# A change to a kernel

A Trainium2 kernel in raw Bass. Each change is traced through the code before it is run; then its result is given, and at the end why.

## The inputs

From the reference program:

~~~python
kernel_name = 'mk_gnn_preln_d2_gnn_r8_c65a3f'
~~~

The reference program's inputs, by name, type and shape:

~~~text
x: float32 [12500, 128]
src: int32 [212500]
dst: int32 [212500]
edge_attr_128: float32 [212500, 128]
L0_gnn_W: float32 [128, 128]
L0_gnn_a: float32 [4, 64]
L1_gnn_W_weight: float32 [384, 128]
L1_gnn_b_weight: float32 [128]
L1_gnn_W_gate: float32 [384, 128]
L1_gnn_b_gate: float32 [128]
~~~

## The kernel

This version passes the check below. Parts that the changes do not touch are left out, as marked.

~~~python
from contextlib import ExitStack
import concourse.bass as bass
from concourse import mybir
P = 128
F = 128
HEADS, HD = 4, 32
J = 8
GE = J * P
U = 4
C = 4
PN = 125
NT = C * PN
TW = F + HEADS
YW = 2 * F + 8
XU = 4
B = 32
# ... lines 17 to 20 left out
H = P // 2
# ... lines 22 to 29 left out
def gnn_kernel(nc, x, src, dst, edge_attr, W, a, W_weight, b_weight, W_gate, b_gate, out):
    N, E = x.shape[0], src.shape[0]
    G = -(-E // (GE * U)) * U
    PAD = N + P
    PAD_SRC = -(-N // P) * P
    FULL, REST = E // GE, E % GE
    CH = [(k, min(P, G - k)) for k in range(0, G, P)]
    PADDED = [k for k, (g0, n) in enumerate(CH) if g0 + n > FULL]
    T = N // NT
    WINDOWS = -(-N // P)
    GU = G // U
# ... lines 41 to 47 stand in the diff
        def sb(name, shape, dt=F32):
            return ctx.enter_context(nc.sbuf_tensor(name, shape, dt))
        def sem(name):
            return ctx.enter_context(nc.semaphore(name))
        def sems(name, n):
            return [sem(f"{name}{i}") for i in range(n)]
# ... lines 54 to 57 left out
        x1 = dram("x1", [N + P, F])
        late = dram("late", [N + P, F])
# ... lines 60 to 69 left out
        ident = sb("ident", [P, P])
        ident_b = sb("ident_b", [P, P], BF16)
        before_b = sb("before_b", [P, 4, P], BF16)
# ... lines 73 to 75 left out
        zeros = sb("zeros", [P, 2 * F])
# ... lines 77 to 79 left out
        less_three = sb("less_three", [P, 1])
        tail = sb("tail", [P, 4, YW])
        w0 = sb("w0", [P, F])
        a_diag = sb("a_diag", [P, 2 * HEADS])
        w0t = sb("w0t", [P, TW + HEADS])
        w_nodes = sb("w_nodes", [P, 4 * F])
        w_edge = sb("w_edge", [P, 2 * F])
        bias_row = sb("bias_row", [1, 2 * F])
        bias = sb("bias", [P, 2 * F])
# ... lines 89 to 108 left out
        win_src_i = sb("win_src_i", [P, KH], I32)
        run0 = sb("run0", [P, B], I32)
# ... lines 111 to 118 stand in the diff
        stats = sb("stats", [P, XU, C, 6])
        mv = sb("mv", [P, XU, C, 2])
        std = sb("std", [P, XU, C])
        rstd = sb("rstd", [P, XU, C])
        xn = sb("xn", [P, XU, C, F])
        ht = sb("ht", [P, 2, NT])
# ... lines 125 to 129 left out
        nodes_w = sb("nodes_w", [P, U, 2 * F])
        ea = sb("ea", [P, U, J * F])
        gat = sb("gat", [P, U, J * TW])
        rows = sb("rows", [P, U, J, YW])
# ... lines 134 to 138 left out
        lin = sb("lin", [P, J, HEADS])
        to_edge = sb("to_edge", [P, 2, GE])
        to_node = sb("to_node", [P, 2, GE])
# ... lines 142 to 148 stand in the diff
        iota_m_ps = ps[:, 5, P + J * HEADS:P + J * HEADS + 2 * B]
        att = ps[:, 5, P:P + J * HEADS].rearrange("p (j h) -> p j h", j=J)
        tp = ps[:, 6, :]
        hot_r = hot[:].rearrange("p t (r b j) -> p t r b j", r=4, b=B)
        hot_j = hot[:].rearrange("p t (j r b) -> p t j r b", j=J, r=4)
        to_edge_b = to_edge[:, 0, :].bitcast(BF16)[:, 0:GE]
# ... lines 155 to 164 stand in the diff
                "p (s e) -> p s e", s=2)
        def prep_real(k, s):
            return ea[:, 2 * k + s, :]
        diag = to_edge[:, 0, 0:4 * P].rearrange("p (c n) -> p c n", c=4)
        same = to_edge[:, 1, 0:2 * P].rearrange("p (h n) -> p h n", h=2)
# ... lines 170 to 173 left out
        consts, weights, w_ps, w_sb = sem("consts"), sem("weights"), sem("w_ps"), sem("w_sb")
        edges_in = sem("edges_in")
        prep_dve, prep_diag, prep_ps = sem("prep_dve"), sem("prep_diag"), sem("prep_ps")
        real_up, turned, idx_up = sem("real_up"), sem("turned"), sem("idx_up")
        hist_hot, hist_ps, hist_up, total_ps = sem("hist_hot"), sem("hist_ps"), sem("hist_up"), sem("total_ps")
        first_up, first_ps = sem("first_up"), sem("first_ps")
        counted_up, counted_ps = sem("counted_up"), sem("counted_ps")
        windows_known = sem("windows_known")
        tails = sem("tails")
        x_in = sems("x_in", XU)
        x_stored, t_stored = sems("x_stored", XU), sems("t_stored", XU)
# ... lines 185 to 189 left out
        past_waits = sem("past_waits")
        pass_dve = sems("pass_dve", 3)
        pass_go, pass_done = sems("pass_go", 3), sems("pass_done", 3)
        rel_up, rel_b_up = sems("rel_up", 2), sems("rel_b_up", 2)
        spread_up, to_edge_up = sems("spread_up", 2), sems("to_edge_up", 2)
        slot_up, msgs0, expanded = sem("slot_up"), sem("msgs0"), sem("expanded")
        gathered, sdw_in = sems("gathered", U), sems("sdw_in", U)
        dve0, to_node0 = sem("dve0"), sem("to_node0")
        acc_up, copied0 = sem("acc_up"), sem("copied0")
        x1_in, x1_st = sem("x1_in"), sem("x1_st")
        hot_up, turned_ps, turned_sb = sem("hot_up"), sem("turned_ps"), sem("turned_sb")
        counts_ps = sem("counts_ps")
        run_dve, digits_up = sem("run_dve"), sem("digits_up")
        equal_ps, earlier_up, places_ps, picked_up, pos_up = (
            sem("equal_ps"), sem("earlier_up"), sem("places_ps"), sem("picked_up"), sem("pos_up"))
        ea_in, bw_in = sems("ea_in", U), sems("bw_in", U)
        ea_tp, ea_t, z1_up, part_up = sem("ea_tp"), sem("ea_t"), sem("z1_up"), sem("part_up")
        dve1, sidx_up = sem("dve1"), sem("sidx_up")
        placed = sems("placed", U)
        all_placed = sem("all_placed")
        rows_in, aw_in = sems("rows_in", U), sems("aw_in", U)
# ... lines 211 to 217 stand in the diff
        def node_rows(table, t):
            return table[bass.ds(t * NT, NT), :].rearrange("(p c) f -> p (c f)", c=C)
        LAST, LC = 10, N // PN // 10
        flat_rows = rows[:].rearrange("p s j f -> p (s j f)")
        flat_ea = ea[:].rearrange("p s f -> p (s f)")
# ... lines 223 to 228 left out
        def slot_rounds(s, layer):
            return layer * (T // XU + (1 if s == 0 else 0))
        block = ctx.enter_context(nc.Block())
        @block.sync
        def _(sp):
            sp.wait_ge(consts, N_PADS)
# ... lines 235 to 257 stand in the diff
                if layer == 0:
                    sp.wait_ge(x_stored[s], 16 * (i + 1))
                else:
                    sp.wait_ge(node_xn, T + t - XU + 1)
                sp.dma_start(xt[0:PN, s].rearrange("p c f -> p (c f)"),
                             node_rows(x1 if layer else x, t)).then_inc(x_in[s], 16)
            def nodes(layer):
                with sp.Fori(0, T // XU) as i:
                    for s in range(XU):
                        load_nodes(layer, XU * i + s, i, s)
                load_nodes(layer, T - 1, T // XU, 0)
                sp.wait_ge(nodes_done, layer + 1)
# ... lines 270 to 283 stand in the diff
                        first = window_start(U * i + s)
                        sp.dma_start(sdw[:, s, :], score_dst[bass.ds(first, P), :]).then_inc(sdw_in[s], 16)
                sp.sem_inc(pass_done[0], 1)
            sp.wait_ge(pass_done[0], 2 * passes + 1)
            sp.sem_inc(past_waits, 1)
            nodes(1)
            def load_edges(g, s, n):
# ... lines 291 to 293 left out
                last = whole + (P // 2 if n == GE else 1)
                rows_of = edge_attr[bass.ds(g * GE, n), :] if n else None
                if whole:
                    sp.dma_start(ea[0:whole, s, :], rows_of[0:whole * J, :].rearrange(
                        "(p j) f -> p (j f)", j=J)).then_inc(ea_in[s], 16)
                else:
                    sp.sem_inc(ea_in[s], 16)
# ... lines 301 to 305 left out
            def load_part(turn, g, s, n):
                sp.wait_ge(z1_up, 4 * (U * turn + s + 1))
                sp.sem_inc(past_waits, 1)
                first = window_start(g)
# ... lines 310 to 326 left out
            with sp.Fori(0, passes2) as w:
                sp.wait_ge(pass_go[2], w + 1)
                sp.sem_inc(past_waits, 1)
                with sp.Fori(0, GU) as i:
                    for s in range(U):
                        sp.wait_ge(pre_up, 4 * (U * (w * GU + i) + s + 1))
                        load_rows(U * i + s, s)
                        for side in range(2):
                            first = sp.value_load(win_src_i[0:1, bass.ds(2 * (U * i + s) + side, 1)], min_val=0, max_val=N)
# ... lines 336 to 352 left out
        def _(pool):
# ... lines 354 to 459 left out
            passes = pool.value_load(passes_i[0:1, 0, 2:3], min_val=1, max_val=WINDOWS)
# ... lines 461 to 473 left out
            with pool.Fori(0, passes) as w:
                with pool.Fori(0, GU) as i:
                    turn = pool.snap(w * GU + i)
                    for s in range(U):
                        q = U * turn + s
                        pool.wait_ge(sidx_up, q + 1)
                        for j in range(J):
                            if j % 2 == 0:
                                pool.wait_ge(part_up, 4 * q + j // 2 + 5)
                                pool.sem_inc(past_waits, 1)
                            nc.gpsimd.indirect_dma_start(
                                out=parts, out_offset=bass.IndirectOffsetOnAxis(ap=sidx[:, s, j:j + 1], axis=0),
                                in_=rows[:, s, j, :], in_offset=None,
                                bounds_check=(G + 1) * GE - 1, oob_is_err=True,
                            ).then_inc(placed[s], 16)
            for s in range(U):
# ... lines 490 to 496 stand in the diff
                with pool.Fori(0, GU) as i:
# ... lines 498 to 511 stand in the diff
            pe.wait_ge(consts, N_CONST)
            pe.wait_ge(weights, N_WEIGHT)
            pe.transpose(ps[:, 0, 0:F], w0[:], ident[:])
            pe.matmul(ps[:, 1, 0:2 * HEADS], w0[:], a_diag[:], start=True, stop=True)
            pe.matmul(ps[:, 2, 0:2 * F], ones[0:1, :], bias_row[:], start=True, stop=True).then_inc(w_ps, 1)
            pe.wait_ge(prep_diag, 1)
            for c in range(4):
                mmi = pe.matmul(ps[:, 4 + c // 2, (c % 2) * P:(c % 2) * P + P], ones[:], diag[:, c, :],
                                start=True, stop=True)
            mmi.then_inc(prep_ps, 1)
            pe.wait_ge(w_sb, 3)
            pe.wait_ge(windows_known, 1)
            for k, (g0, n) in enumerate(CH):
                for s in range(2):
                    pe.wait_ge(real_up, 2 * k + s + 1)
                    for j in range(J):
                        mmi = pe.transpose(ps[:, 4 * k + 2 * s + j // 4, (j % 4) * P:(j % 4) * P + n],
                                           prep_real(k, s)[0:n, j * P:(j + 1) * P], ident[0:n, 0:n])
                    mmi.then_inc(turned, 1)
# ... lines 531 to 533 left out
            with pe.Fori(0, GU) as i:
                for s in range(U):
                    pe.wait_ge(hist_hot, U * i + s + 1)
                    for h in range(2):
                        mmi = pe.matmul(ps[:, 0, 2 * F * h:2 * F * (h + 1)],
                                        hot_r[:, s % 2, 0, B // 2 * h:B // 2 * (h + 1), :].rearrange("p b u -> p (b u)"),
                                        hot_r[:, s % 2, 2].rearrange("p b u -> p (b u)"), start=False, stop=False,
                                        skip_group_check=True)
# ... lines 542 to 544 left out
            for h in range(2):
                mmi = pe.matmul(ps[:, 1, 0:B], same[:, h, :], hist[:, h, :], start=(h == 0), stop=(h == 1))
# ... lines 547 to 553 left out
            def node_turned(layer, t, s):
# ... lines 555 to 558 left out
                for c in range(C):
                    mmi = pe.transpose(tp[:, c * PN:(c + 1) * PN], xn[0:PN, s, c, :], ident[0:PN, 0:PN])
                mmi.then_inc(node_tp, 1)
            def node_products(layer, t, s):
# ... lines 563 to 567 left out
                for c in range(C):
# ... lines 569 to 571 left out
                    mmi = pe.matmul(ps[0:PN, c, 0:width], ht[:, s % 2, c * PN:(c + 1) * PN], wt[:, 0:width],
                                    start=True, stop=True)
                    if layer == 1 and c % 2 == 1:
                        mmi.then_inc(half_up, 1)
                if layer == 0:
                    mmi.then_inc(node_ps, 1)
# ... lines 578 to 584 left out
            def spread_rel(phase, f):
                pe.wait_ge(rel_b_up[phase], f)
                for j in range(J):
                    mmi = pe.matmul(spread[:, j // 4, (j % 4) * P:(j % 4 + 1) * P],
                                    rel_b[:, j:j + 1].to_broadcast([P, P]), ident_b[:], start=True, stop=True)
                mmi.then_inc(spread_up[phase], 1)
            nodes(0)
            pe.wait_ge(node_out, T + 1)
            passes = pe.value_load(passes_i[0:1, 0, 2:3], min_val=1, max_val=WINDOWS)
            def find_places(s, q):
# ... lines 595 to 611 stand in the diff
                pe.wait_ge(to_node0, q + 1)
                pe.wait_ge(copied0, q + 2)
                pe.wait_ge(msgs0, q + 1)
                out_ps = ps[:, 4, 0:F]
                for j in range(J):
                    mmi = pe.matmul(out_ps, to_node[:, s % 2, j * P:(j + 1) * P],
                                    msg[:, s % 2, j * F:(j + 1) * F], start=(j == 0), stop=(j == J - 1))
                mmi.then_inc(acc_up, 1)
            def match_keys(s, q):
                pe.wait_ge(turned_sb, 2 * q + 2)
                for h in range(2):
# ... lines 623 to 639 stand in the diff
                    for k in range(3):
                        mmi = pe.matmul(ps[:, 6, j * HEADS:(j + 1) * HEADS], to_edge_b[:, j * P:(j + 1) * P],
                                        sdw[:, s, k * HEADS:(k + 1) * HEADS], start=(k == 0), stop=(k == 2))
                mmi.then_inc(expanded, 1)
                spread_rel(0, q + w + 2)
                if s > 0 or not first:
                    match_keys((s - 1) % U, q - 1)
            with pe.Fori(0, passes) as w:
                spread_rel(0, w * G + w + 1)
                for s in range(U):
                    by_dst_step(s, w * G + s, w * GU, w, True)
                with pe.Fori(0, GU - 1) as i:
                    turn = pe.snap(w * GU + i + 1)
                    for s in range(U):
# ... lines 654 to 663 stand in the diff
                find_places(U - 1, q - 1)
# ... lines 665 to 698 stand in the diff
                for u in range(J // 2):
                    mmi = pe.transpose(ps[:, s % 2, u * P:(u + 1) * P], by_src[:, s, u].rearrange("p a n -> p (a n)"),
                                       ident[:])
                mmi.then_inc(to_edge_ps, 1)
            def add_sources(s, q, turn):
                pe.wait_ge(to_edge2, q + 1)
                pe.wait_ge(aw_in[s], 32 * (turn + 1))
                for u in range(J // 2):
                    if u % 2 == 0:
                        pe.wait_ge(pre_up, 4 * (U - 1) + 4 * q + u + 2)
                    for a in range(2):
                        mmi = pe.matmul(ps[:, 4 + 2 * a + u // 2, (u % 2) * 2 * F:(u % 2 + 1) * 2 * F],
                                        to_edge[a * H:(a + 1) * H, s % 2, u * P:(u + 1) * P],
                                        nodes_w[a * H:(a + 1) * H, s, :], start=True, stop=True)
                        if u % 2 == 1:
                            mmi.then_inc(z2_up, 1)
            def sum_rows(s, q):
                pe.wait_ge(copied2, 2 * q + 2)
                for u in range(J // 2):
                    if u % 2 == 0:
                        pe.wait_ge(m_up, 2 * q + u // 2 + 5)
                    for a in range(2):
                        at = (u // 2 * 4 + 2 * a + u % 2) * F
                        mmi = pe.matmul(ps[a * H:(a + 1) * H, 2 + a, 0:F], by_src[:, s, u, a, :],
                                        msg[:, s % 2, at:at + F], start=(u == 0), stop=(u == J // 2 - 1))
                mmi.then_inc(sum_up, 1)
# ... lines 725 to 730 left out
            with pe.Fori(0, passes2) as w:
                for s in range(U):
                    by_src_step(s, w * G + s, w * GU, True)
                with pe.Fori(0, GU - 1) as i:
                    turn = pe.snap(w * GU + i + 1)
                    for s in range(U):
                        by_src_step(s, U * turn + s, turn, False)
                add_sources(U - 1, w * G + G - 1, w * GU + GU - 1)
                for s in range(1, U):
# ... lines 740 to 750 stand in the diff
            act.sem_inc(node_out, 1)
            act.sem_inc(a_second, 2)
            act.sem_inc(ea_t, 2)
            act.sem_inc(part_up, 4)
            act.wait_ge(consts, N_CONST)
            def root(n, s):
                act.wait_ge(node_var, n + 1)
                nc.scalar.activation(std[0:PN, s, :], mv[0:PN, s, :, 1], ACT.Sqrt,
                                     bias=eps[0:PN, :]).then_inc(node_std, 1)
            def relu_out(layer, t, s):
                act.wait_ge(node_tp, t + layer * T + 1)
                nc.scalar.activation(ht[:, s % 2], tp[:, 0:NT], ACT.Relu).then_inc(node_ht, 1)
            def outs(layer, t, i, s):
                act.wait_ge(t_stored[s], 32 * (i + slot_rounds(s, layer) + 1))
                if layer == 0:
# ... lines 766 to 768 left out
                    nc.scalar.activation(sd_rest[0:PN, s], ps[0:PN, 0:C, TW:TW + HEADS], ACT.Copy).then_inc(node_out, 1)
# ... lines 770 to 794 left out
            passes = act.value_load(passes_i[0:1, 0, 2:3], min_val=1, max_val=WINDOWS)
            with act.Fori(0, passes) as w:
                act.wait_ge(pass_go[0], w + 1)
                act.sem_inc(past_waits, 1)
                with act.Fori(0, GU) as i:
                    turn = act.snap(w * GU + i)
                    for s in range(U):
                        q = U * turn + s
                        act.sem_inc(past_waits, 1)
# ... lines 804 to 810 stand in the diff
                        act.dma_start(x1w[:], x1[bass.ds(first, P), :]).then_inc(x1_in, 16)
                        for h in range(2):
                            act.wait_ge(equal_ps, 2 * q + h + 1)
                            nc.scalar.activation(earlier[:, 4 * h:4 * h + 4, :].rearrange("p j e -> p (j e)"),
                                                 ps[:, 2 + h, :], ACT.Relu, bias=less_three[:]).then_inc(earlier_up, 1)
                        act.wait_ge(copied0, q + 3)
                        act.dma_start(x1[bass.ds(first, P), :], x1o[:]).then_inc(x1_st, 16)
# ... lines 818 to 837 stand in the diff
                act.wait_ge(z2_up, 4 * q + 4)
                nc.scalar.activation(to_edge[:, s % 2, 0:512], ps[:, s % 2, :], ACT.Copy).then_inc(to_edge2, 1)
# ... lines 840 to 843 left out
                                         ACT.Sigmoid).then_inc(acts, 1)
            def evict_sums(s, q):
# ... lines 846 to 852 stand in the diff
                if s > 0 or not first:
                    gate((s - 1) % U, q - 1)
                if s >= 3 or not first:
                    evict_sums((s - 3) % U, q - 3)
            with act.Fori(0, passes2) as w:
                act.wait_ge(pass_go[2], w + 1)
                act.sem_inc(past_waits, 1)
# ... lines 860 to 869 left out
            act.sem_inc(past_waits, 1)
            for k in range(LAST):
                if k >= 6:
                    act.wait_ge(both_added, k - 5)
                act.dma_start(sums_b(k), last_rows(late, k)).then_inc(late_in[k % 6], 16)
        @block.vector
        def _(dve):
            dve.sem_inc(expanded, U)
            dve.sem_inc(picked_up, 2)
            dve.sem_inc(digits_up, 1)
            dve.sem_inc(z1_up, 4 * U)
            dve.sem_inc(pre_up, 4 * U)
# ... lines 882 to 888 stand in the diff
            step = [0]
            def link(ins):
# ... lines 891 to 897 stand in the diff
                    link(nc.vector.tensor_copy(prep_real(k, s).rearrange("g (j p) -> g p j", j=J),
                                               prep_int(k)[:, s, :].rearrange("g (p j) -> g p j", j=J)))
                    dve.sem_inc(real_up, 1)
                e = prep_int(k)[0:n, 1, :]
                link(nc.vector.tensor_reduce(ends[0:n, k:k + 1], e, AX.X, ALU.min))
                link(nc.vector.scalar_tensor_tensor(prep_tmp[0:n], e, float(N), e, ALU.is_lt, ALU.mult))
# ... lines 904 to 911 left out
            nc.vector.tensor_copy(w0t[:, F:TW + HEADS], ps[:, 1, 0:2 * HEADS]).then_inc(w_sb, 1)
            nc.vector.tensor_copy(bias[:], ps[:, 2, 0:2 * F]).then_inc(w_sb, 1)
# ... lines 914 to 937 left out
            link(nc.vector.tensor_scalar(low, src_i[:, 0:G, :], 4, B - 1, ALU.arith_shift_right, ALU.bitwise_and))
            link(nc.vector.tensor_copy(key[:, 0:G, 1, :], low))
# ... lines 940 to 946 stand in the diff
            def one_hot_once(s, g):
                return nc.vector.tensor_tensor(
                    hot_r[:, s % 2, 0:4:2], iota_b[:, 0:2], key[:, bass.ds(g, 1), :, :].rearrange(
                        "p g d j -> p (g d) j").unsqueeze(2).to_broadcast([P, 2, B, J]), ALU.is_equal)
            dve.sem_inc(hist_ps, 2)
            with dve.Fori(0, GU) as i:
# ... lines 953 to 974 left out
            at, d = 1, 1
            while d < B:
                link(nc.vector.tensor_copy(total[:, 3 - at, 0:d], total[:, at, 0:d]))
                link(nc.vector.tensor_tensor(total[:, 3 - at, d:B], total[:, at, d:B], total[:, at, 0:B - d], ALU.add))
                at, d = 3 - at, 2 * d
# ... lines 980 to 1060 left out
            def windows(phase, w, done):
                to, to_i, at, step = (win_src, win_src_i, start_src, H) if phase == 2 else (win, win_i, start, P)
# ... lines 1063 to 1069 left out
            def relative(phase, ids, g, s):
                nc.vector.tensor_scalar(rel_b[:], ids, win[:, bass.ds(g, 1)], None, ALU.subtract).then_inc(
                    rel_b_up[phase], 1)
                nc.vector.tensor_scalar(rel[:, s % U, :], ids, win[:, bass.ds(g, 1)], None, ALU.subtract).then_inc(
# ... lines 1074 to 1081 left out
            def dst_of(g):
                return dstf[:, bass.ds(g, 1), :].rearrange("p g j -> p (g j)")
# ... lines 1084 to 1086 left out
            link(nc.vector.tensor_copy(iota_m_ps, iota_m[:, 0:2].rearrange("p r n -> p (r n)")))
            def next_gather(s, g):
                nc.vector.tensor_copy(sidx[:, s, :], src_i[:, bass.ds(g, 1), :].rearrange(
# ... lines 1090 to 1096 stand in the diff
            def split_run(s, q, w):
                dve.wait_ge(run_dve, 3 * q + w + 1)
                nc.vector.tensor_tensor(run[:, 1:J + 1, :], ps[:, 7, 0:J * B].rearrange("p (j b) -> p j b", j=J),
                                        run[:, 0:1, :].to_broadcast([P, J, B]), ALU.add).then_inc(run_dve, 1)
                dve.wait_ge(run_dve, 3 * q + w + 2)
                nc.vector.tensor_tensor(run_parts[:], run[:, 0:J, :], masks[:].unsqueeze(1).to_broadcast([P, J, B]),
                                        ALU.bitwise_and).then_inc(run_dve, 1)
                dve.wait_ge(run_dve, 3 * q + w + 3)
                nc.vector.tensor_scalar(digits[:, s % 2], run_parts[:], middle[:], None, ALU.subtract).then_inc(
                    digits_up, 1)
                nc.vector.tensor_copy(run[:, 0, :], run[:, J, :]).then_inc(run_dve, 1)
            def messages(s, q, turn):
                row = gat[:, s, :].rearrange("p (j f) -> p j f", j=J)
                dve.wait_ge(expanded, U + q + 1)
                dve.wait_ge(gathered[s], 16 * J * (turn + 1))
                nc.vector.tensor_tensor(lin[:], ps[:, 6, 0:J * HEADS].rearrange(
                    "p (j h) -> p j h", j=J), row[:, :, F:TW], ALU.add).then_inc(dve0, 1)
                dve.wait_ge(dve0, 2 * q + 1)
                nc.vector.scalar_tensor_tensor(att, lin[:], SLOPE, lin[:], ALU.mult, ALU.max).then_inc(dve0, 1)
                dve.wait_ge(dve0, 2 * q + 2)
                nc.vector.tensor_tensor(
                    msg[:, s % 2, :].rearrange("p (j h d) -> p j h d", j=J, h=HEADS),
                    row[:, :, 0:F].rearrange("p j (h d) -> p j h d", h=HEADS),
                    att.unsqueeze(3).to_broadcast([P, J, HEADS, HD]), ALU.mult).then_inc(msgs0, 1)
            def add_sums(q):
                dve.wait_ge(acc_up, q + 1)
                dve.wait_ge(x1_in, 16 * (q + 1))
                nc.vector.tensor_tensor(x1o[:], ps[:, 4, 0:F], x1w[:], ALU.add).then_inc(copied0, 1)
            def by_dst_step(s, q, g, turn, w, first):
                f = q + w
                last = s > 0 or not first
# ... lines 1128 to 1131 left out
                dve.wait_ge(spread_up[0], f + 1)
                by_node(to_edge_b).then_inc(to_edge_up[0], 1)
# ... lines 1134 to 1146 stand in the diff
                windows(0, w, 2 * w + 1)
                nc.vector.tensor_copy(run[:, 0, :], run0[:]).then_inc(run_dve, 1)
# ... lines 1149 to 1153 left out
                with dve.Fori(0, GU - 1) as i:
                    turn = dve.snap(w * GU + i + 1)
                    for s in range(U):
                        by_dst_step(s, U * turn + s, U * i + U + s, turn, w, False)
                q = w * G + G
                messages(U - 1, q - 1, w * GU + GU - 1)
# ... lines 1160 to 1167 stand in the diff
                dve.wait_ge(spread_up[0], (w + 1) * (G + 1))
            nodes(1)
            link(nc.vector.tensor_copy(start[:], base[:]))
            dve.wait_ge(nodes_done, 2)
            link(nc.vector.memset(rows[:, :, :, 2 * F + 1:YW], 0.0))
            with dve.Fori(0, passes) as w:
# ... lines 1174 to 1176 left out
                by_node(to_edge[:, 0, :]).then_inc(to_edge_up[1], 1)
                with dve.Fori(0, GU) as i:
                    turn = dve.snap(w * GU + i)
                    for s in range(U):
# ... lines 1181 to 1183 left out
                        at = rel[:, s, :]
                        dve.wait_ge(rel_up[1], f + 1)
                        nc.vector.tensor_scalar(above[:], at, 0.0, None, ALU.is_ge).then_inc(dve1, 1)
# ... lines 1187 to 1279 left out
~~~

## The check

Each version is built for the chip and then run in the instruction-level simulator with its race detector on. The run must end, and the outputs must be finite and agree with the reference within bounds. A version can fail by a data race, a semaphore race, a deadlock, NaN or inf, wrong values, a read of memory that it has not written, or a refusal by the build. The simulator fills memory that was never written with NaN and refuses most reads of bytes that still belong to an earlier tile.

## Change 1, to the kernel above

~~~diff
--- before.py
+++ after.py
@@ -41,7 +41,8 @@
     GC = G + U
     TAIL = (G + 1) * GE - E
     KH = 2 * G + 2
-    assert N % (10 * PN) == 0 and N % NT == 0 and T % XU == 1 and T // XU >= 2
+    ZERO = -(-N // GU // 2) * 2
+    assert N % (10 * PN) == 0 and N <= ZERO * GU <= N + P and ZERO <= 2 * P and N % NT == 0 and T % XU == 1 and T // XU >= 2
     assert GU >= 2 and FULL >= G - U and len(CH) == 2
     assert PAD_SRC < N + P and PAD_SRC < B * B * NODES_IN_BUCKET and (G + 1) * GE <= 2 * MIDDLE and TAIL % 4 == 0 and TAIL // 4 <= 4 * P and TAIL // 4 % 4 and U == 4
     with ExitStack() as ctx:
@@ -111,8 +112,8 @@
         run = sb("run", [P, J + 1, B], I32)
         run_parts = sb("run_parts", [P, J, B], I32)
         digits = sb("digits", [P, 2, J, B], BF16)
-        hot = sb("hot", [P, 2, 4 * B * J], BF16)
-        hot_t = sb("hot_t", [P, J, P], BF16)
+        hot = sb("hot", [P, U, 4 * B * J], BF16)
+        hot_t = sb("hot_t", [P, 2, J, P], BF16)
         earlier = sb("earlier", [P, J, P], BF16)
         picked = sb("picked", [P, J, B])
         xt = sb("xt", [P, XU, C, F])
@@ -142,7 +143,6 @@
         msg = sb("msg", [P, 2, GE])
         x1w = sb("x1w", [P, F])
         x1o = sb("x1o", [P, F])
-        eat = sb("eat", [P, 2, 4 * P])
         ps = ctx.enter_context(nc.psum_tensor("ps", [P, 8, 512], F32))
         spread = ps[:, 0:2, :]
         iota_ps = ps[:, 5, 0:P]
@@ -155,10 +155,11 @@
         ab = rows[:].rearrange("p s j f -> p s (j f)")[:, :, 0:2 * C * 2 * F].rearrange(
             "p s (h c f) -> p s h c f", h=2, c=C)
         flat_gat = gat[:].rearrange("p s f -> p (s f)")
+        eat = flat_gat[:, 0:4 * 4 * P].rearrange("p (r h n) -> p r h n", r=2, h=2)
         pre = flat_gat[:, 0:2 * J * 2 * F].rearrange("p (r j f) -> p r j f", r=2, j=J)
         sig = ea[:, 0:2, :].rearrange("p r (j f) -> p r j f", j=J)
         by_src = to_node[:].rearrange("p r n -> p (r n)").rearrange("p (s u a n) -> p s u a n", s=U, u=J // 2, a=2)
-        sums = [x1o, x1w]
+        sums = [xn[:, k, 0, :] for k in range(4)]
         HALVES = ((0, 0), (0, 1), (1, 0), (1, 1))
         def prep_int(k):
             return rows[:, k].rearrange("p j f -> p (j f)")[:, 0:2 * GE].bitcast(I32).rearrange(
@@ -211,7 +212,7 @@
         rel2_up, to_node2, to_edge_ps, to_edge2 = sem("rel2_up"), sem("to_node2"), sem("to_edge_ps"), sem("to_edge2")
         z2_up, pre_up, acts, m_up = sem("z2_up"), sem("pre_up"), sem("acts"), sem("m_up")
         sum_up, copied2 = sem("sum_up"), sem("copied2")
-        zeroed, added, sums_added = sem("zeroed"), sem("added"), sem("sums_added")
+        zeroed, added, sums_added = sem("zeroed"), sems("added", 2), sem("sums_added")
         both_in, late_in, out_st, both_added = sems("both_in", 6), sems("late_in", 6), sems("out_st", 6), sem("both_added")
         N_PADS, N_CONST = 1 + 2 * len(PADDED), 30 + 2 * len(PADDED)
         N_WEIGHT = 16 * (1 + 2 * HEADS + 6 + 2)
@@ -235,23 +236,22 @@
             for k, (g0, n) in enumerate(CH):
                 full = max(0, min(n, FULL - g0))
                 for s, arr in enumerate((src, dst)):
-                    even = full // 16 * 16
-                    sp.dma_start(prep_int(k)[0:even, s, :], arr[g0 * GE:(g0 + even) * GE].rearrange(
+                    sp.dma_start(prep_int(k)[0:full, s, :], arr[g0 * GE:(g0 + full) * GE].rearrange(
                         "(g e) -> g e", e=GE)).then_inc(edges_in, 16)
-                    if even < full:
-                        sp.dma_start(prep_int(k)[even:full, s, :], arr[(g0 + even) * GE:(g0 + full) * GE].rearrange(
-                            "(g e) -> g e", e=GE)).then_inc(edges_in, 16)
-                    else:
-                        sp.sem_inc(edges_in, 16)
                     if REST and g0 <= FULL < g0 + n:
                         sp.dma_start(prep_int(k)[full:full + 1, s, 0:REST],
                                      arr[FULL * GE:E].rearrange("(g e) -> g e", g=1)).then_inc(edges_in, 16)
                     else:
                         sp.sem_inc(edges_in, 16)
+            sp.dma_start(w0[:], W).then_inc(weights, 16)
             for h in range(HEADS):
                 for i in range(2):
                     sp.dma_start(a_diag[h * HD:(h + 1) * HD, i * HEADS + h:i * HEADS + h + 1],
                                  a[h:h + 1, i * HD:(i + 1) * HD].rearrange("o d -> d o")).then_inc(weights, 16)
+            for i, w in enumerate((W_weight, W_gate)):
+                sp.dma_start(w_nodes[:, i * F:(i + 1) * F], w[0:F, :]).then_inc(weights, 16)
+                sp.dma_start(w_nodes[:, (2 + i) * F:(3 + i) * F], w[F:2 * F, :]).then_inc(weights, 16)
+                sp.dma_start(w_edge[:, i * F:(i + 1) * F], w[2 * F:3 * F, :]).then_inc(weights, 16)
             for i, b in enumerate((b_weight, b_gate)):
                 sp.dma_start(bias_row[:, i * F:(i + 1) * F], b.rearrange("(o f) -> o f", o=1)).then_inc(weights, 16)
             def load_nodes(layer, t, i, s):
@@ -270,14 +270,13 @@
             def window_start(g):
                 return sp.value_load(win_i[0:1, bass.ds(g, 1)], min_val=0, max_val=N)
             nodes(0)
-            sp.dma_start(late[0:N, :].rearrange("(p c) f -> p c f", p=PN),
-                         zeros[0:PN, 0:F].unsqueeze(1).to_broadcast([PN, N // PN, F])).then_inc(zeroed, 16)
-            sp.dma_start(late[N:N + P, :], zeros[:, 0:F]).then_inc(zeroed, 16)
             passes = sp.value_load(passes_i[0:1, 0, 2:3], min_val=1, max_val=WINDOWS)
             with sp.Fori(0, passes) as w:
                 sp.wait_ge(pass_go[0], w + 1)
                 sp.sem_inc(past_waits, 1)
                 with sp.Fori(0, GU) as i:
+                    sp.dma_start(late[bass.ds(i * ZERO, ZERO), :].rearrange("(p c) f -> p (c f)", c=2),
+                                 zeros[0:ZERO // 2, :]).then_inc(zeroed, 16)
                     for s in range(U):
                         sp.wait_ge(expanded, U * (w * GU + i) + s + 1)
                         sp.sem_inc(past_waits, 1)
@@ -490,7 +489,10 @@
                 pool.wait_ge(placed[s], 16 * J * GU * passes + 32)
             pool.sem_inc(all_placed, 1)
             passes2 = pool.value_load(passes_i[0:1, 1, 2:3], min_val=1, max_val=2 * WINDOWS)
-            pool.wait_ge(zeroed, 32)
+            pool.wait_ge(zeroed, 16 * GU * passes)
+            pool.sem_inc(past_waits, 1)
+            for a in range(2):
+                pool.dma_start(late[N + a * H:N + (a + 1) * H, :], zeros[0:H, 0:F]).then_inc(added[a], 16)
             with pool.Fori(0, passes2) as w:
                 pool.wait_ge(pass_go[2], w + 1)
                 pool.sem_inc(past_waits, 1)
@@ -498,14 +500,17 @@
                     turn = pool.snap(w * GU + i)
                     for s in range(U):
                         q = U * turn + s
+                        first = [pool.value_load(win_src_i[0:1, bass.ds(2 * (U * i + s) + a, 1)], min_val=0, max_val=N)
+                                 for a in range(2)]
                         pool.wait_ge(copied2, 2 * q + 4)
                         for a in range(2):
+                            pool.wait_ge(added[a], 16 * q + 16)
                             pool.sem_inc(past_waits, 1)
-                            first = pool.value_load(win_src_i[0:1, bass.ds(2 * (U * i + s) + a, 1)], min_val=0, max_val=N)
-                            pool.dma_start((x1, late)[a][bass.ds(first, H), :], sums[s % 2][a * H:(a + 1) * H, :],
-                                           accum_op=ALU.add).then_inc(added, 16)
-                        pool.wait_ge(added, 32 * q + 32)
+                            pool.dma_start((x1, late)[a][bass.ds(first[a], H), :], sums[s][a * H:(a + 1) * H, :],
+                                           accum_op=ALU.add).then_inc(added[a], 16)
                         pool.sem_inc(sums_added, 1)
+                for a in range(2):
+                    pool.wait_ge(added[a], 16 * (w * G + G) + 16)
                 pool.sem_inc(pass_done[2], 1)
         @block.tensor
         def _(pe):
@@ -595,17 +600,17 @@
                 pe.wait_ge(earlier_up, 2 * q + 2)
                 for j in range(J):
                     at = ps[:, 7, (J + j) * B:(J + j + 1) * B]
-                    pe.matmul(at, hot_t[:, j, :], digits[:, s % 2, j, :], start=True, stop=False)
+                    pe.matmul(at, hot_t[:, s % 2, j, :], digits[:, s % 2, j, :], start=True, stop=False)
                     mmi = pe.matmul(at, earlier[:, j, :], ones_b[:], start=False, stop=True)
                 mmi.then_inc(places_ps, 1)
             def turn_keys(s, q):
                 pe.wait_ge(hot_up, q + 1)
                 for j in range(J):
-                    twice = hot_j[:, s % 2, j].rearrange("p r b -> p (r b)")
+                    twice = hot_j[:, s, j].rearrange("p r b -> p (r b)")
                     pe.matmul(ps[:, 2 + j // 4, (j % 4) * P:(j % 4 + 1) * P], twice, ident_b[:],
                               start=True, stop=True).then_inc(turned_ps, 1)
                     mmi = pe.matmul(ps[:, 7, j * B:J * B], twice,
-                                    hot_j[:, s % 2, j, 2, :].unsqueeze(1).to_broadcast([P, J - j, B]),
+                                    hot_j[:, s, j, 2, :].unsqueeze(1).to_broadcast([P, J - j, B]),
                                     start=(j == 0), stop=(j == J - 1), skip_group_check=True)
                 mmi.then_inc(counts_ps, 1)
             def sum_messages(s, q):
@@ -623,17 +628,17 @@
                     pe.matmul(ps[:, 2 + h, :], ident_b[:], before_b[:].rearrange("p t n -> p (t n)"),
                               start=True, stop=False, skip_group_check=True)
                     for j in range(4 * h, 4 * h + 4):
-                        mmi = pe.matmul(ps[:, 2 + h, (j % 4) * P:(j % 4 + 1) * P], hot_t[:, j, :],
-                                        hot_t[:, j, :], start=False, stop=(j % 4 == 3), skip_group_check=True)
+                        mmi = pe.matmul(ps[:, 2 + h, (j % 4) * P:(j % 4 + 1) * P], hot_t[:, s % 2, j, :],
+                                        hot_t[:, s % 2, j, :], start=False, stop=(j % 4 == 3), skip_group_check=True)
                     mmi.then_inc(equal_ps, 1)
             def by_dst_step(s, q, turn, w, first):
                 if s > 0 or not first:
                     pe.wait_ge(digits_up, q)
-                    pe.wait_ge(picked_up, q + 1 if s == 1 and first else q)
-                    if s > 1 or not first:
-                        find_places((s - 2) % U, q - 2)
                     turn_keys((s - 1) % U, q - 1)
                     sum_messages((s - 1) % U, q - 1)
+                    if s > 1 or not first:
+                        pe.wait_ge(picked_up, q)
+                        find_places((s - 2) % U, q - 2)
                 pe.wait_ge(to_edge_up[0], q + 1)
                 pe.wait_ge(sdw_in[s], 16 * (turn + 1))
                 for j in range(J):
@@ -654,10 +659,10 @@
                         by_dst_step(s, U * turn + s, turn, w, False)
                 q = w * G + G
                 pe.wait_ge(digits_up, q)
+                turn_keys(U - 1, q - 1)
+                sum_messages(U - 1, q - 1)
                 pe.wait_ge(picked_up, q)
                 find_places(U - 2, q - 2)
-                turn_keys(U - 1, q - 1)
-                sum_messages(U - 1, q - 1)
                 match_keys(U - 1, q - 1)
                 pe.wait_ge(digits_up, q + 1)
                 pe.wait_ge(picked_up, q + 1)
@@ -665,34 +670,43 @@
             nodes(1)
             pe.wait_ge(a_second, 2 * T + 2)
             pe.wait_ge(b_second, 2 * T + 2)
+            def turn_edges(s, q, turn):
+                pe.wait_ge(ea_in[s], 32 * (turn + 1))
+                for h in range(2):
+                    pe.wait_ge(ea_t, 2 * q + h + 1)
+                    for j in range(4 * h, 4 * h + 4):
+                        mmi = pe.transpose(ps[:, 2 + h, (j % 4) * P:(j % 4 + 1) * P],
+                                           ea[:, s, j * F:(j + 1) * F], ident[:])
+                    mmi.then_inc(ea_tp, 1)
+            def edge_products(s, q, f, turn):
+                pe.wait_ge(to_edge_up[1], f + 1)
+                spread_rel(1, f + 2)
+                pe.wait_ge(bw_in[s], 16 * (turn + 1))
+                pe.wait_ge(ea_t, 2 * q + 4)
+                for k in range(4):
+                    pe.wait_ge(part_up, 4 * q + k + 1)
+                    for j in range(2 * k, 2 * k + 2):
+                        z = ps[:, 4 + k, (j % 2) * 2 * F:(j % 2 + 1) * 2 * F]
+                        pe.matmul(z, eat[:, s % 2, j // 4, (j % 4) * P:(j % 4 + 1) * P], w_edge[:],
+                                  start=True, stop=False)
+                        mmi = pe.matmul(z, to_edge[:, s % 2, j * P:(j + 1) * P], nodes_w[:, s, :],
+                                        start=False, stop=True)
+                    mmi.then_inc(z1_up, 1)
             with pe.Fori(0, passes) as w:
                 spread_rel(1, w * G + w + 1)
-                with pe.Fori(0, GU) as i:
+                turn_edges(0, w * G, w * GU)
+                with pe.Fori(0, GU - 1) as i:
                     turn = pe.snap(w * GU + i)
                     for s in range(U):
                         q = U * turn + s
-                        f = q + w
-                        pe.wait_ge(ea_in[s], 32 * (turn + 1))
-                        for h in range(2):
-                            pe.wait_ge(ea_t, 2 * q + h + 1)
-                            for j in range(4 * h, 4 * h + 4):
-                                mmi = pe.transpose(ps[:, 2 + h, (j % 4) * P:(j % 4 + 1) * P],
-                                                   ea[:, s, j * F:(j + 1) * F], ident[:])
-                            mmi.then_inc(ea_tp, 1)
-                        pe.wait_ge(to_edge_up[1], f + 1)
-                        spread_rel(1, f + 2)
-                        pe.wait_ge(bw_in[s], 16 * (turn + 1))
-                        for k in range(4):
-                            if k % 2 == 0:
-                                pe.wait_ge(ea_t, 2 * q + k // 2 + 3)
-                            pe.wait_ge(part_up, 4 * q + k + 1)
-                            for j in range(2 * k, 2 * k + 2):
-                                z = ps[:, 4 + k, (j % 2) * 2 * F:(j % 2 + 1) * 2 * F]
-                                pe.matmul(z, eat[:, j // 4, (j % 4) * P:(j % 4 + 1) * P], w_edge[:],
-                                          start=True, stop=False)
-                                mmi = pe.matmul(z, to_edge[:, s % 2, j * P:(j + 1) * P], nodes_w[:, s, :],
-                                                start=False, stop=True)
-                            mmi.then_inc(z1_up, 1)
+                        turn_edges((s + 1) % U, q + 1, turn if s < U - 1 else turn + 1)
+                        edge_products(s, q, q + w, turn)
+                turn = pe.snap(w * GU + GU - 1)
+                for s in range(U):
+                    q = U * turn + s
+                    if s < U - 1:
+                        turn_edges(s + 1, q + 1, turn)
+                    edge_products(s, q, q + w, turn)
             passes2 = pe.value_load(passes_i[0:1, 1, 2:3], min_val=1, max_val=2 * WINDOWS)
             def turn_over(s, q):
                 pe.wait_ge(to_node2, q + 1)
@@ -740,11 +754,6 @@
                     sum_rows(s, w * G + G - U + s)
         @block.scalar
         def _(act):
-            act.dma_start(w0[:], W).then_inc(weights, 16)
-            for i, w in enumerate((W_weight, W_gate)):
-                act.dma_start(w_nodes[:, i * F:(i + 1) * F], w[0:F, :]).then_inc(weights, 16)
-                act.dma_start(w_nodes[:, (2 + i) * F:(3 + i) * F], w[F:2 * F, :]).then_inc(weights, 16)
-                act.dma_start(w_edge[:, i * F:(i + 1) * F], w[2 * F:3 * F, :]).then_inc(weights, 16)
             act.sem_inc(copied0, 2)
             act.sem_inc(copied2, 2)
             act.sem_inc(x1_st, 16)
@@ -804,7 +813,7 @@
                         first = act.value_load(win_i[0:1, bass.ds(U * i + s, 1)], min_val=0, max_val=N)
                         for h in range(2):
                             act.wait_ge(turned_ps, 8 * q + 4 * h + 4)
-                            nc.scalar.activation(hot_t[:, 4 * h:4 * h + 4, :].rearrange("p j e -> p (j e)"),
+                            nc.scalar.activation(hot_t[:, s % 2, 4 * h:4 * h + 4, :].rearrange("p j e -> p (j e)"),
                                                  ps[:, 2 + h, :], ACT.Copy).then_inc(turned_sb, 1)
                         act.wait_ge(x1_st, 16 * (q + 1))
                         act.sem_inc(past_waits, 1)
@@ -818,20 +827,31 @@
                 act.wait_ge(x1_st, 16 * (w * G + G + 1))
                 act.sem_inc(pass_done[0], 1)
             nodes(1)
+            def evict_turned(s, q):
+                for h in range(2):
+                    act.wait_ge(ea_tp, 2 * q + h + 1)
+                    nc.scalar.activation(eat[:, s % 2, h, :], ps[:, 2 + h, :], ACT.Copy).then_inc(ea_t, 1)
+            def evict_rows(s, q, turn):
+                act.wait_ge(placed[s], 16 * J * turn + 32)
+                for k in range(4):
+                    act.wait_ge(z1_up, 4 * U + 4 * q + k + 1)
+                    nc.scalar.activation(rows[:, s, 2 * k:2 * k + 2, 0:2 * F],
+                                         ps[:, 4 + k, :].rearrange("p (j f) -> p j f", j=2),
+                                         ACT.Copy).then_inc(part_up, 1)
             with act.Fori(0, passes) as w:
-                with act.Fori(0, GU) as i:
+                evict_turned(0, w * G)
+                with act.Fori(0, GU - 1) as i:
                     turn = act.snap(w * GU + i)
                     for s in range(U):
                         q = U * turn + s
-                        for h in range(2):
-                            act.wait_ge(ea_tp, 2 * q + h + 1)
-                            nc.scalar.activation(eat[:, h, :], ps[:, 2 + h, :], ACT.Copy).then_inc(ea_t, 1)
-                        act.wait_ge(placed[s], 16 * J * turn + 32)
-                        for k in range(4):
-                            act.wait_ge(z1_up, 4 * U + 4 * q + k + 1)
-                            nc.scalar.activation(rows[:, s, 2 * k:2 * k + 2, 0:2 * F],
-                                                 ps[:, 4 + k, :].rearrange("p (j f) -> p j f", j=2),
-                                                 ACT.Copy).then_inc(part_up, 1)
+                        evict_turned(s + 1, q + 1)
+                        evict_rows(s, q, turn)
+                turn = act.snap(w * GU + GU - 1)
+                for s in range(U):
+                    q = U * turn + s
+                    if s < U - 1:
+                        evict_turned(s + 1, q + 1)
+                    evict_rows(s, q, turn)
             passes2 = act.value_load(passes_i[0:1, 1, 2:3], min_val=1, max_val=2 * WINDOWS)
             def evict_edges(s, q):
                 act.wait_ge(to_edge_ps, q + 1)
@@ -846,7 +866,7 @@
                 act.wait_ge(sum_up, q + 5)
                 act.wait_ge(sums_added, q + 1)
                 for a in range(2):
-                    nc.scalar.activation(sums[s % 2][a * H:(a + 1) * H, :], ps[a * H:(a + 1) * H, 2 + a, 0:F],
+                    nc.scalar.activation(sums[s][a * H:(a + 1) * H, :], ps[a * H:(a + 1) * H, 2 + a, 0:F],
                                          ACT.Copy).then_inc(copied2, 1)
             def by_src_step(s, q, first):
                 evict_edges(s, q)
@@ -882,7 +902,7 @@
             dve.sem_inc(z2_up, 8)
             dve.sem_inc(m_up, 4)
             dve.sem_inc(sum_up, 4)
-            dve.sem_inc(sums_added, 2)
+            dve.sem_inc(sums_added, 3)
             dve.sem_inc(b_second, 2)
             for k in range(3):
                 dve.sem_inc(pass_done[k], 1)
@@ -891,7 +911,7 @@
                 step[0] += 1
                 ins.then_inc(prep_dve, 1)
                 dve.wait_ge(prep_dve, step[0])
-            dve.wait_ge(edges_in, 96 * len(CH))
+            dve.wait_ge(edges_in, 64 * len(CH))
             link(nc.vector.memset(ends[:], 0.0))
             for k, (g0, n) in enumerate(CH):
                 for s in range(2):
@@ -940,7 +960,7 @@
             dve.sem_inc(idx_up, 1)
             def one_hot(s, g):
                 return nc.vector.tensor_tensor(
-                    hot_j[:, s % 2].rearrange("p j (d r) b -> p j d (r b)", d=2),
+                    hot_j[:, s].rearrange("p j (d r) b -> p j d (r b)", d=2),
                     iota_m_ps.unsqueeze(1).unsqueeze(1).to_broadcast([P, J, 2, 2 * B]),
                     key[:, bass.ds(g, 1), :, :].rearrange("p g d j -> p j (g d)").unsqueeze(3).to_broadcast(
                         [P, J, 2, 2 * B]), ALU.is_equal)
@@ -1090,7 +1110,7 @@
                     "p g j -> p (g j)")).then_inc(slot_up, 1)
             def pick(s, q, g):
                 nc.vector.tensor_tensor(picked[:], ps[:, 7, J * B:2 * J * B].rearrange("p (j b) -> p j b", j=J),
-                                        hot_j[:, s % 2, :, 2, :], ALU.mult).then_inc(picked_up, 1)
+                                        hot_j[:, s, :, 2, :], ALU.mult).then_inc(picked_up, 1)
                 dve.wait_ge(picked_up, q + 3)
                 nc.vector.tensor_reduce(pos[:, bass.ds(g, 1), :].rearrange("p g j -> p (g j)"), picked[:], AX.X,
                                         ALU.add).then_inc(pos_up, 1)
@@ -1134,13 +1154,14 @@
                 relative(0, dst_of(g + 1), g + 1, s + 1)
                 if last:
                     dve.wait_ge(counts_ps, q)
-                    if s > 1 or not first:
-                        pick((s - 2) % U, q - 2, g - 2)
                     split_run((s - 1) % U, q - 1, w)
                 one_hot(s, g).then_inc(hot_up, 1)
                 dve.wait_ge(rel_up[0], f + 1)
                 dve.wait_ge(copied0, q + 1)
                 by_edge(s, iota_ps).then_inc(to_node0, 1)
+                if s > 1 or not first:
+                    dve.wait_ge(places_ps, q - 1)
+                    pick((s - 2) % U, q - 2, g - 2)
                 if last:
                     add_sums(q - 1)
             with dve.Fori(0, passes) as w:
@@ -1160,8 +1181,9 @@
                 dve.wait_ge(msgs0, q)
                 next_gather(U - 1, G - 1 + U)
                 dve.wait_ge(counts_ps, q)
+                split_run(U - 1, q - 1, w)
+                dve.wait_ge(places_ps, q - 1)
                 pick(U - 2, q - 2, G - 2)
-                split_run(U - 1, q - 1, w)
                 add_sums(q - 1)
                 dve.wait_ge(places_ps, q)
                 pick(U - 1, q - 1, G - 1)
~~~

### Trace

1. Hunks in order.
- `ZERO` and an assert: zeroing chunk, N, GU.
- `hot` grows to U slots and `hot_t` to two. The `eat` tensor goes and becomes a view of `gat` columns 0:2048.
- `sums` becomes four `xn` slices. `added` becomes two semaphores.
- sp: edge loads unsplit (`edges_in`), weight loads moved in from act (`weights`), `late` zeroed in chunks inside the pass loop (`zeroed`).
- pool: `late` tail zeroing; per-side `added[a]` waits.
- PE phase 0: `turn_keys`/`sum_messages` now precede `find_places` (banks 2, 3, 4, 7). Slot indices of `hot_j` and `hot_t` change.
- PE phase 1: `turn_edges` runs one step ahead (banks 2, 3; `ea_t`, `ea_tp`).
- act: weight DMAs out, `hot_t[:, s % 2]`, `evict_turned` one ahead, `sums[s]`.
- DVE: `sums_added` 3, `edges_in` 64 per chunk, `one_hot`/`pick` on slot s, `pick` after `by_edge` behind `places_ps`.

2. Counts at start-up. Each (k, s) now gives 16 + 16 on `edges_in`, so 64 per k, matching `64 * len(CH)`. `weights` gets 1 + 8 + 6 + 2 DMAs, which is `N_WEIGHT`. Both close.

3. Zeroing. `zeros[0:ZERO // 2, :]` is [ZERO/2, 256] and the rearranged `late` slice is [ZERO/2, 2*128]. The assert keeps `ZERO * GU` within N + P. Pool waits `16 * GU * passes`, equal to the increments. Is pass w+1's zeroing ordered after pass w's write of the same rows? No printed sp line waits on `zeroed`, and the Trainium skill's page "DMA: Bandwidth & Descriptors" states that two DMAs on one queue are not ordered in their writes. With passes of 2 or more, two writes to the same bytes have no wait on `zeroed` between them. The value of `passes` is data and not printed, so this one is conditional.

4. Phase 2 sums. `sums_added` starts at 3. For item q act waits q + 1, so pool has issued item q-3. Issuing q-3 required `added[a] >= 16*(q-3)+16`, of which 16 come from the tail zeroing, so items up to q-4 have landed on both sides. `sums[s]` was last read by item q-4. Trips: q=2 needs 3 (initial), q=3 needs item 0 issued, q=4 needs item 1 issued and item 0 landed. The slot is free. Side 0 goes to `x1` and side 1 to `late`, each chained by its own semaphore.

5. Phase 1. `turn_edges(q+1)` at half h waits `ea_t >= 2q+h+3`; `ea_t` starts at 2, so that is the eviction of half h of q. `edge_products(q)` waits 2q+4, both halves. `evict_turned(q+1)` writes the `eat` slot read by `edge_products(q-1)`, and it waits for `ea_tp` from transposes issued after those matmuls; matmuls complete in program order. In the loop `evict_turned(4, q+1)` uses 4 % 2 = 0, the slot PE reads. Sound. Whether prefetched gathers into `gat` have landed before `eat` is written depends on left-out pool lines.

6. Phase 0, `hot` and `hot_t`. `one_hot(q)` writes slot s, last read by item q-4 in `pick(q-4)` on DVE (two steps earlier) and in PE's `turn_keys(q-4)`. `hot_t` of item q-1 is written to slot (q-1)%2, last used for q-3 in `find_places(q-3)`, which PE ran before `turn_keys(q-1)`. Since act waits `turned_ps`, the slot is free.

7. Phase 0, banks 2 and 3. Writers: `turn_keys` (`ps[:, 2 + j // 4, ...]`) and `match_keys` (`ps[:, 2 + h, :]`). Reader of the second: act's `earlier` activation, from `ps[:, 2 + h, :]`, incrementing `earlier_up`. What holds the next `turn_keys` until that read is done? In the old order `find_places(q-2)` ran before `turn_keys(q-1)`, and its first line is `pe.wait_ge(earlier_up, 2 * q + 2)`, that is 2(q-2)+2, both halves of item q-2. Now `turn_keys(q-1)` comes first.

8. First trip where it matters, w=0, PE step s=2, q=2. Step 1 ended with `match_keys(0)`, writing banks 2 and 3 and raising `equal_ps` to 2. Step 2 then does:
- `pe.wait_ge(digits_up, 2)`: initial 1 plus `split_run(0)`, which DVE runs in its step 1 after `counts_ps >= 1`;
- in `turn_keys(1)`, `pe.wait_ge(hot_up, 2)`: `one_hot(1)`, also DVE step 1;
- the matmul into `ps[:, 2, 0:128]` with `start=True`.
`split_run(0)` depends on `turn_keys(0)` counts, `one_hot(1)` on DVE's own order. Neither waits on `earlier_up`.

9. Could an indirect chain close it? `match_keys(0)` waits `turned_sb >= 2`, which act raises before its `earlier` activations. `expanded`, `rel_b_up` and `to_edge_up` do not come from act's reads. DVE's `pick` now has `places_ps`, but at this trip no `find_places` has run. The waits on `copied0` and `msgs0` stand inside `sum_messages(1)`, after `turn_keys(1)`. So act may still be reading bank 2 or 3 (512 columns each) while PE overwrites the same bytes. Nothing orders them.

10. A middle trip, q=10: `turn_keys(9)` needs `digits_up >= 10` (`split_run(8)`) and `hot_up >= 10`. `pick(7)` follows both in DVE step 9, and even `places_ps` for item 7 only implies `earlier` of item 7. Item 8's `earlier` read remains open. At the pass end `turn_keys(U - 1, q - 1)` again precedes `find_places(U - 2, q - 2)` with its `earlier_up` wait. The hole recurs in nearly every step.

11. Bank 7. After `turn_keys(q-1)` raises `counts_ps` to q, DVE's `split_run(q-1)` reads columns 0:256. PE goes on through `sum_messages` to `find_places(q-2)`, writing columns 256:512. Its `picked_up >= q` means `pick(q-3)`, and no printed wait requires `split_run(q-1)`. Likewise `turn_keys(q)` waits `digits_up >= q+1` and `hot_up >= q+1`, both before `pick(q-2)` reads bank 7. The skill's PSUM page says two engines on one bank and quadrant collide even at disjoint columns.

12. Deadlock? `places_ps >= 1` in DVE step 2 needs `find_places(0)`: `earlier_up` 2 from step 1, `picked_up` 2 initial, `sum_messages(1)` fed by earlier DVE work (`msgs0`, raised earlier if its left-out call stands before `pick`). Act's `copied0 >= q+3` needs `add_sums(q)`, behind `places_ps >= q`, behind `earlier` of q-1. No cycle shows.

13. Ranking. The lost `earlier_up` order on banks 2 and 3 is met first, in the third step of the first pass, for any data, on the same bytes. The bank 7 pairs follow, and repeated zeroing is conditional. The forecast is a data race report in phase 0.

Verdict before the run: it fails with a data race (chance of passing: 4 in 100).

### Result

The version failed with a data race.

~~~text
PsumBankConflict: PSUM bank conflict (core 0): Activation READ(ps) and the earlier PE WRITE(ps) both use PSUM bank 2, partitions 0-31, and nothing orders them: the earlier instruction is PE instruction #774 and engine Activation is only synchronized with PE instructions through #762.
Prior Instruction I-2229 :  PE Matmult out=[dt.float32@ps_set+1408:[[4096, 128], [1, 128]]] in=[dt.bfloat16@ident_b_set:[[128, 128], [1, 128]], dt.bfloat16@hot_set+1408:[[4096, 128], [1, 128]]] start_tensor_calc=True stop_tensor_calc=True tile_size=(128, 128) tile_position=(0, 0)  update:S[turned_ps]++1
Current Instruction I-4300 : ACT Activation wait:S[equal_ps]>=R[Activation_tmp_4297] out=[dt.bfloat16@earlier_set:[[1024, 128], [1, 512]]] in=[dt.float32@ps_set+1024:[[4096, 128], [1, 512]], dt.float32@less_three_set:[[1, 128], [1, 1]], 1, 0] func=ActivationFunctionType.Relu  update:S[earlier_up]++1
~~~

## Trying a fix

Steps 7 and 8 found this: the `PE WRITE` #774, updating `turned_ps`, belongs to `turn_keys`; the `Activation READ` of bank 2 updates `earlier_up`. `turn_keys` must wait for the preceding item's `earlier_up`. Step 11's bank 7 pairs need `picked_up` and `digits_up`; for step 3's zeroing a wait on `zeroed` is added.

~~~diff
--- before.py
+++ after.py
@@ -274,4 +274,5 @@
             with sp.Fori(0, passes) as w:
                 sp.wait_ge(pass_go[0], w + 1)
+                sp.wait_ge(zeroed, 16 * GU * w)
                 sp.sem_inc(past_waits, 1)
                 with sp.Fori(0, GU) as i:
@@ -606,4 +607,5 @@
             def turn_keys(s, q):
                 pe.wait_ge(hot_up, q + 1)
+                pe.wait_ge(earlier_up, 2 * q)
                 for j in range(J):
                     twice = hot_j[:, s, j].rearrange("p r b -> p (r b)")
@@ -635,8 +637,9 @@
                 if s > 0 or not first:
                     pe.wait_ge(digits_up, q)
+                    pe.wait_ge(picked_up, q + 1 if s == 1 and first else q)
                     turn_keys((s - 1) % U, q - 1)
                     sum_messages((s - 1) % U, q - 1)
                     if s > 1 or not first:
-                        pe.wait_ge(picked_up, q)
+                        pe.wait_ge(digits_up, q + 1)
                         find_places((s - 2) % U, q - 2)
                 pe.wait_ge(to_edge_up[0], q + 1)
@@ -660,7 +663,8 @@
                 q = w * G + G
                 pe.wait_ge(digits_up, q)
+                pe.wait_ge(picked_up, q)
                 turn_keys(U - 1, q - 1)
                 sum_messages(U - 1, q - 1)
-                pe.wait_ge(picked_up, q)
+                pe.wait_ge(digits_up, q + 1)
                 find_places(U - 2, q - 2)
                 match_keys(U - 1, q - 1)
~~~

Banks 2 and 3 are rewritten only after the earlier item's ACT reads. In bank 7, `find_places(q-2)` follows `split_run(q-1)`, and the next `turn_keys` follows the last `pick`. Each awaited event needs only PE work already issued, so no deadlock shows. The message-feeding order and the gathers into `gat`, now shared with `eat`, rest on left-out lines; a second fault hidden there is the main risk. Chance of passing: 66 in 100.

The patched version failed with a data race.

~~~text
RaceCondition: Single-core race (core 0)
WRITE(picked) without proper synchronization with prior op READ(picked) which is DVE instruction #4056, but this WRITE is only synchronized with DVE instructions through #4055.
Prior Instruction I-6550 : DVE TensorReduce wait:S[picked_up]>=R[DVE_tmp_6547] out=[dt.float32@pos_set+1648:[[1696, 128], [1, 8]]] in=[dt.float32@picked_set:[[256, 128], [32, 8], [1, 32]]] op=AluOpType.add axis=AxisListType.X  update:S[pos_up]++1
Current Instruction I-6557 : DVE TensorTensor wait:S[places_ps]>=R[DVE_tmp_6523] out=[dt.float32@picked_set:[[256, 128], [1, 256]]] in=[dt.float32@ps_set+3840:[[4096, 128], [1, 256]], dt.bfloat16@hot_set+3136:[[4096, 128], [128, 8], [1, 32]]] op=AluOpType.mult  update:S[picked_up]++1
~~~

### A second try, on top of the first

The PSUM fault is gone; the first patch left another open. `TensorReduce` of `pick` #4056 (current pass-end item G-2, as `pos` offset 1648 is item 206) still reads `picked` when the `WRITE` of `pick(U - 1, ...)` comes. Inside `pick`, the `picked_up` wait covers only the preceding multiply, #4055. Formerly `split_run(U - 1, ...)` stood after `pick(U - 2, ...)`: its `digits_up` was awaited by PE before `find_places(U - 1, ...)`, so `places_ps` covered the reduce. The change moved it in front. In the loop a later `split_run` still stands between two picks. A repair needs a wait on a DVE completion behind the reduce: `add_sums(q - 1)` is one, raising `copied0` to 2 + q. The count of `pos_up` may rest on left-out lines, so `copied0` is used.

~~~diff
--- before.py
+++ after.py
@@ -1190,4 +1190,5 @@
                 pick(U - 2, q - 2, G - 2)
                 add_sums(q - 1)
+                dve.wait_ge(copied0, q + 2)
                 dve.wait_ge(places_ps, q)
                 pick(U - 1, q - 1, G - 1)
~~~

`copied0` starts at 2 and `add_sums(q - 1)` is its q-th increment, so `q + 2` is exact at every pass end. DVE itself has issued that increment, whose inputs do not await the last `pick`; no deadlock follows. The reduce precedes it in DVE order and is covered. Phase 1's prefetch, `eat` over `gat` and phase 2's sums are probably not yet reached by the check, so a further fault there remains the risk. Chance of passing: 66 in 100.

The patched version passed the check.

The run confirms both reported races gone in the check; the patched version was not run on a chip. It cures them by order. `turn_keys` can no longer run ahead of act's preceding `earlier` read, an overlap the change allowed. The reduce and the later write of `picked` stand in one in-order Vector queue with `add_sums(q - 1)` between them, so the last wait may do no more than meet the check's rule; the PSUM fault is cured by the first patch. The bank 7 waits and the `zeroed` wait were not tested alone. Avoiding `pos_up` rested on left-out lines.

## Why change 1 failed

The deciding rule, from the message and the Trainium skill's PSUM page, is that two engines' accesses to one bank and quadrant must be ordered. Before the change, `find_places(q - 2)` stood ahead of `turn_keys(q - 1)`, and its `pe.wait_ge(earlier_up, 2 * q + 2)` covered act's read.

The second fault follows a rule of the check: place in the Vector queue alone does not order a write after an earlier read of the same SBUF bytes. The write needs a wait, directly or through another engine, on the increment of that read or of a later Vector compute instruction, or an explicit drain. At the pass end that order used to come from the `split_run` that followed the reduce. Its own waits on `run_dve` for increments issued after the reduce gave the order directly, which the second try did not name, and PE's wait for its `digits_up` increment gave it indirectly.

A chip could be harmed by the PSUM fault: where the two accesses overlap in time, the page gives `PSUM_COLLISION` with mostly wrong read data, and here the same bytes are overwritten too.

The trace in hindsight. The forecast was right, by the true cause: steps 7 and 8 decided it and hold. Step 11's bank 7 pairs follow from the printed waits, though no run reported them; the patched version orders them too. For step 3's repeated zeroing the patched version adds a `zeroed` wait, but no run shows whether there were two passes. The trace did not look at `picked`, where the second fault lay: moving `split_run` ahead of `pick` at the pass end took away an order between two picks. Step 5 left the gathers into `gat`, and step 12 the call of `messages`, to lines left out.

To carry over. When a change moves one block ahead of another, list the waits inside the block that used to come first. Check whether one of them held back the moved block's PSUM writes until another engine's read of that bank was done. Then check whether an increment in the moved block was what told a later writer that an earlier read had finished.
